# A change to a kernel

A Trainium2 kernel in raw Bass for eight cores. Each change is traced through the code before it is run; then its result is given, and at the end why.

## The inputs

From the reference program:

~~~python
kernel_name = 'mk_conv_seq_d1_conv_nchw256_fca91c'
_drawn_inputs = setup_inputs
def setup_inputs(seed: int = 0):
    np.random.seed(seed)
    _w = jnp.asarray
    def _rec_inputs():
        import jax
        import jax.numpy as jnp
        _gk = jax.random.key(seed)
        x = -0.0002091 + 1 * jax.random.normal(jax.random.fold_in(_gk, 1), (32, 256, 56, 56), jnp.float32)
        return x
    x = _rec_inputs()
    def _L0_conv_setup():
        import jax, jax.numpy as jnp
        import numpy as np
        N, C, H, W = (32, 256, 56, 56)
        COUT = 256
        E = 4
        D = 64
        EPS = 1e-05
        def _batchnorm(x, scale, bias):
            m = jnp.mean(x, axis=(0, 2, 3), keepdims=True)
            v = jnp.var(x, axis=(0, 2, 3), keepdims=True)
            xn = (x - m) * jax.lax.rsqrt(v + EPS)
            return xn * scale[None, :, None, None] + bias[None, :, None, None]
        key = jax.random.key(seed)
        ks = jax.random.split(key, 8)
        x = jax.random.normal(ks[0], (N, C, H, W), dtype=jnp.float32)
        dw_w = jax.random.normal(ks[1], (C, 1, 3, 3), dtype=jnp.float32) * 0.1
        bn1_scale = jnp.ones((C,), jnp.float32)
        bn1_bias = jnp.zeros((C,), jnp.float32)
        proj_w = jax.random.normal(ks[2], (D, C), dtype=jnp.float32) * 0.05
        proj_b = jnp.zeros((D,), jnp.float32)
        prototypes = jax.random.normal(ks[3], (E, D), dtype=jnp.float32) * 0.02
        gamma = jnp.array(1.0, jnp.float32)
        expert_w = jax.random.normal(ks[4], (E, COUT, C), dtype=jnp.float32) * 0.05
        bn2_scale = jnp.ones((COUT,), jnp.float32)
        bn2_bias = jnp.zeros((COUT,), jnp.float32)
        return {'x': x, 'dw_w': dw_w, 'bn1_scale': bn1_scale, 'bn1_bias': bn1_bias, 'proj_w': proj_w, 'proj_b': proj_b, 'prototypes': prototypes, 'gamma': gamma, 'expert_w': expert_w, 'bn2_scale': bn2_scale, 'bn2_bias': bn2_bias}
    _L0_conv_all = _L0_conv_setup()
    _L0_conv_in = {k: v for k, v in _L0_conv_all.items() if k in ('dw_w', 'bn1_scale', 'bn1_bias', 'proj_w', 'proj_b', 'prototypes', 'gamma', 'expert_w', 'bn2_scale', 'bn2_bias', )}
    del _L0_conv_all
    return {
        "x": x,
        "L0_conv_dw_w": _L0_conv_in["dw_w"],
        "L0_conv_bn1_scale": _L0_conv_in["bn1_scale"],
        "L0_conv_bn1_bias": _L0_conv_in["bn1_bias"],
        "L0_conv_proj_w": _L0_conv_in["proj_w"],
        "L0_conv_proj_b": _L0_conv_in["proj_b"],
        "L0_conv_prototypes": _L0_conv_in["prototypes"],
        "L0_conv_gamma": _L0_conv_in["gamma"],
        "L0_conv_expert_w": _L0_conv_in["expert_w"],
        "L0_conv_bn2_scale": _L0_conv_in["bn2_scale"],
        "L0_conv_bn2_bias": _L0_conv_in["bn2_bias"],
    }
def setup_inputs(seed=0):
    import zlib
    import numpy as np
    out = dict(_drawn_inputs(seed))
    spreads = {'L0_conv_bn1_scale': (1.0, 0.2),
     'L0_conv_bn1_bias': (0.0, 0.1),
     'L0_conv_proj_b': (0.0, 0.676),
     'L0_conv_bn2_scale': (1.0, 0.2),
     'L0_conv_bn2_bias': (0.0, 0.1)}
    factors = {}
    for name, (base, spread) in spreads.items():
        noise = np.random.default_rng([zlib.crc32(name.encode()), seed]).standard_normal(out[name].shape)
        drawn = base * np.exp(spread * noise) if base else spread * noise
        out[name] = jnp.asarray(drawn.astype(out[name].dtype))
    for name, factor in factors.items():
        out[name] = (out[name] * factor).astype(out[name].dtype)
    return out
~~~

## The kernel

This version passes the check below. Parts that the changes do not touch are left out, as marked.

~~~python
from contextlib import ExitStack
import numpy as np
import concourse.bass as bass
from concourse import mybir
fp32 = mybir.dt.float32
bf16 = mybir.dt.bfloat16
ALU = mybir.AluOpType
ACT = mybir.ActivationFunctionType
AX = mybir.AxisListType
N, C, H, W = 32, 256, 56, 56
E, D, COUT = 4, 64, 256
EPS = 1e-5
CORES = 8
OWN = COUT // CORES
P = 128
G = C // P
PIX = N * H * W
TAPS = 9
SIDE = 8
POS = SIDE * SIDE
HALO = 2
GRID = H // SIDE
GRID_ROW = GRID * N
COLS = GRID * GRID_ROW
DOWN = COLS - GRID_ROW
SUB = COLS // 4
PAIRS = C // 2
X_SLOTS, STAGE_SLOTS = 4, 4
BANK = 512
TOP = [(r, c) for c in reversed(range(SIDE)) for r in range(HALO)]
LEFT = [(r, c) for c in range(HALO) for r in range(HALO, SIDE)]
INNER = [(r, c) for r in range(HALO, SIDE) for c in range(HALO, SIDE)]
QUAD = P // 4
BASE = TOP + LEFT + INNER
SOURCE = BASE[:QUAD]
BELOW_AT, BASE_AT, BESIDE_AT = 0, QUAD, 3 * QUAD
CORNER_FROM, CORNER_AT, CORNER_STEP = len(TOP) - 4, QUAD // 2, 4
UNUSED = (-1, -1)
WINDOW = [(r + SIDE, c) for r, c in TOP] + [UNUSED] * (QUAD - CORNER_AT) + BASE + [(r, c + SIDE) for r, c in SOURCE]
for _i, (_r, _c) in enumerate(TOP[CORNER_FROM:]):
    WINDOW[CORNER_AT + _i * CORNER_STEP] = (_r + SIDE, _c + SIDE)
LAST_ROW = slice(BELOW_AT, BELOW_AT + len(TOP), 2)
LAST_COL = slice(SOURCE.index((0, 0)), SOURCE.index((SIDE - 1, 0)) + 1)
CORNER_LAST_ROW = slice(WINDOW.index((SIDE, SIDE + 1)), QUAD, 2 * CORNER_STEP)
CORNER_LAST_COL = slice(WINDOW.index((SIDE, SIDE)), QUAD, CORNER_STEP)
LAST_COL_ROWS = [r for r, c in SOURCE[LAST_COL]] + [r for r, c in WINDOW[CORNER_LAST_COL]]
_USED = [w for w in WINDOW if w != UNUSED and max(w) < SIDE + HALO]
assert len(WINDOW) == P and BELOW_AT + len(TOP) == CORNER_AT and len(BASE) == POS
assert set(_USED) == {(r, c) for r in range(SIDE + HALO) for c in range(SIDE + HALO)} and len(_USED) == len(set(_USED))
assert WINDOW[LAST_ROW] == [(SIDE, c) for c in reversed(range(SIDE))] and all(c == 0 for r, c in SOURCE[LAST_COL])
assert WINDOW[CORNER_LAST_ROW] == [(SIDE, SIDE + 1), (SIDE, SIDE)] and all(c == SIDE for r, c in WINDOW[CORNER_LAST_COL])
TERMS = 3
ROW_GROUPS = 4
GROUP_ROWS = TERMS * TAPS
PLACE = POS // ROW_GROUPS * P
BLOCK_PAIRS = 8
BLOCK_CH = 2 * BLOCK_PAIRS
BLOCKS = PAIRS // BLOCK_PAIRS
AT_ONCE = 16
PARTS = POS // AT_ONCE
OF_GROUP = AT_ONCE // ROW_GROUPS
PART_COLS = OF_GROUP * BLOCK_CH
AHEAD = 2
PART_PAIRS = [i for i in range(BLOCK_PAIRS) if i % 3][:PARTS]
PREPARE_AT = 4
KEPT = 192
KEPT_FIRST = 88
SENT = COLS - KEPT
ALL_TILES = PIX // P
SENT_TILES = POS * SENT // P
TILES = 8
TILES_OF = [2, 6] + [TILES] * (SENT_TILES // TILES - 1)
SENT_UNITS = len(TILES_OF)
TILES_OF += [TILES] * ((ALL_TILES - SENT_TILES) // TILES)
TILE_FROM = [sum(TILES_OF[:u]) for u in range(len(TILES_OF) + 1)]
UNITS = len(TILES_OF)
CV_SLOTS = 3
EXPERT_COLS = E * OWN
COLUMNS = EXPERT_COLS + D + E
TILE_AT = BANK // 2
FLUSHES = 16
FLUSH_PAIRS = PAIRS // FLUSHES
BLOCK_ENDS = [33, 65, 86, 95, UNITS]
MEASURED_PER_UNIT = 4
PIECES = 16
PIECE_TILES = ALL_TILES // PIECES
PIECE = PIECE_TILES * OWN
R_SLOTS, RING_SLOTS, LATE_SLOTS = 5, 4, 5
OWN_AT = [2 * FLUSHES + 8 * (i + 1) for i in range(R_SLOTS)]
X_PLACES = R_SLOTS + RING_SLOTS + LATE_SLOTS
PE_PIECES = (2, 4, 6, 9, 11, 14)
OTHER_PIECES = [i for i in range(PIECES) if i not in PE_PIECES]
SCALE_ORDER = [0, 2, 1, 4, 3, 6, 5, 9, 7, 8, 11, 10, 14, 12, 13, 15]
BANK_TILES = [13, 12, 12, 12]
TERM_AT = 32
TAPS_SIZE = 2 * BLOCK_CH * POS
X_SIZE = X_SLOTS * 2 * COLS
EDGE_SIZE = X_SLOTS * 2 * GRID_ROW
KEPT_SIZE = KEPT_FIRST * KEPT
PROD_SIZE = TILES * (EXPERT_COLS + D)
MIXED = ALL_TILES * OWN
LATE_AT = PROD_SIZE + MIXED
KEPT_AT = TAPS_SIZE + X_SIZE + EDGE_SIZE + PLACE // 2
ARENA = max(KEPT_AT + KEPT_SIZE, LATE_AT + LATE_SLOTS * PIECE)
RING = STAGE_SLOTS * COLS
RESID_KEPT = (PAIRS - KEPT_FIRST) * KEPT
# ... lines 107 to 109 left out
def build(nc, x, x_last_row, x_last_col, taps, term_masks, taps_place, bn1s, bn1b, proj, projT, projb, protoT, gamma,
          experts, bn2s, bn2b, x_own, out):
    conv = nc.dram_tensor("conv_scratch", (PAIRS, G * POS, SENT), fp32, kind="Internal").ap()
    conv_kept_dram = nc.dram_tensor("conv_of_last_columns", (PAIRS, G * POS, KEPT), fp32, kind="Internal").ap()
# ... lines 114 to 117 left out
    with ctx:
        def sb(name, shape, dt=fp32):
            return ctx.enter_context(nc.sbuf_tensor(name, shape, dt))
        def sem(name):
            return ctx.enter_context(nc.semaphore(name))
        arena = sb("taps_x_kept_then_mixture", [P, ARENA])
        taps_at = arena[:, 0:TAPS_SIZE].rearrange("p (b c o) -> p b c o", b=2, o=POS)
        x_all = arena[:, TAPS_SIZE:TAPS_SIZE + X_SIZE]
        x_ring = x_all.rearrange("p (s h q) -> p s h q", s=X_SLOTS, h=2)
        x_rows = x_all.rearrange("p (s y q) -> p s y q", s=X_SLOTS, q=GRID_ROW)
        EDGE_AT = TAPS_SIZE + X_SIZE
        edge = arena[0:QUAD, EDGE_AT:EDGE_AT + EDGE_SIZE].rearrange("p (s y n) -> p s y n", s=X_SLOTS, n=N)
        place = arena[:, EDGE_AT + EDGE_SIZE:KEPT_AT].bitcast(bf16).rearrange("p (i k) -> p i k", k=P)
        kept_first = arena[:, KEPT_AT:KEPT_AT + KEPT_SIZE].rearrange("p (c q) -> p c q", q=KEPT)
        mixed = arena[:, PROD_SIZE:LATE_AT]
        mixture = mixed.rearrange("p (t o) -> p t o", o=OWN)
        SQ_AT = TILES * EXPERT_COLS
# ... lines 135 to 142 left out
        def kept_columns(first, count=1):
            where, at = (kept_first, first) if first < KEPT_FIRST else (kept_second, first - KEPT_FIRST)
            return where[:, at:at + count]
        def x_res(i):
            slot = i % X_PLACES
            where, at = (resid, slot) if slot < R_SLOTS else (ring, slot - R_SLOTS)
            if slot >= R_SLOTS + RING_SLOTS:
                where, at = arena[:, LATE_AT:ARENA], slot - R_SLOTS - RING_SLOTS
            return where[:, at * PIECE:(at + 1) * PIECE].rearrange("p (t o) -> p t o", o=OWN)
# ... lines 152 to 158 left out
        proj_rows = sb("projection_rows", [D, C])
        proto_d = sb("prototypes_by_d", [D, E])
        proj_bias = sb("projection_bias", [D, 1])
        from_bias = sb("prototype_minus_bias", [D, E])
        from_bias_sq = sb("prototype_minus_bias_squared", [D, E])
        linear = sb("linear_of_q", [D, E])
        ones = sb("ones", [D, P])
        term_ones = sb("ones_at_terms", [TERMS * TERM_AT, P], bf16)
        shift_terms = sb("shift_in_terms", [TERMS * TERM_AT, BANK_TILES[0], OWN], bf16)
        shift_high = sb("shift_high", [TERMS * TERM_AT, 2, OWN], bf16)
        shift_rest = sb("shift_rest", [TERMS * TERM_AT, 2, OWN])
        ident = sb("identity", [P, P])
        root_of_one = sb("root_of_one", [D, 1])
        constant = sb("constant_of_distance", [P, E])
        gam = sb("gamma_signs", [P, 3])
        mv1 = sb("mean_var_by_position", [P, PAIRS, 2])
        off_mean = sb("off_mean", [P, PAIRS])
        off_mean_sq = sb("off_mean_squared", [P, PAIRS])
        spread = sb("var_about_channel_mean", [P, PAIRS])
        half_mean = sb("mean_of_half_everywhere", [P, P])
        half_col = sb("mean_of_half", [P, G])
        all_mean = sb("mean_of_all_everywhere", [P, P])
        bn1 = sb("bn1_params", [P, 2, G])
        bn2 = sb("bn2_params", [P, 2, OWN])
        mean1, aff1 = sb("mean1", [P, G]), sb("affine1", [P, 2, G])
        var1, root1, inv1, tmp1 = (sb(f"{n}1", [P, G]) for n in ("var_eps", "root", "inverse", "newton"))
        dist = sb("distances", [P, TILES, E])
        q_norm = sb("q_norm", [P, TILES])
        nearest = sb("nearest", [P, TILES])
        beyond = sb("distance_beyond_nearest", [P, TILES, E])
        exps = sb("exps", [P, TILES, E])
        total = sb("exp_total", [P, TILES])
        inv_total = sb("exp_total_inverse", [P, TILES])
        gates = sb("gates", [P, TILES, E])
        st2 = sb("stats2", [P, OWN // 2, len(BLOCK_ENDS), 2, 3])
        mv2 = sb("mean_var2", [P, OWN, 2])
        off2, off2_sq, spread2 = sb("off_mean2", [P, OWN]), sb("off_mean2_sq", [P, OWN]), sb("spread2", [P, OWN])
        mean2, aff2 = sb("mean2", [P, OWN]), sb("affine2", [P, 2, OWN])
        var2, root2, inv2, tmp2 = (sb(f"{n}2", [P, OWN]) for n in ("var_eps", "root", "inverse", "newton"))
        psum = [ctx.enter_context(nc.psum_tensor(f"psum{i}", [P, 4 * BANK], fp32)) for i in range(2)]
        def unit_psum(u):
            return psum[u % 2][:, 0:TILES_OF[u] * TILE_AT].rearrange("p (t c) -> p t c", c=TILE_AT)
        def part_with(p):
            block, i = p // BLOCK_PAIRS + 1, p % BLOCK_PAIRS
            return (block, PART_PAIRS.index(i)) if block < BLOCKS and i in PART_PAIRS else None
        def parts_by(p):
            return sum(part_with(q) is not None for q in range(p + 1))
        def part_places(block, part):
            return taps_at[:, block % 2, :, AT_ONCE * part:AT_ONCE * (part + 1)].rearrange("p c (g i) -> p c g i", g=ROW_GROUPS)
        def part_psum(half, at):
            return (psum[half].rearrange("p (g q) -> p g q", q=BANK)[:, :, at:at + PART_COLS]
                    .rearrange("p g (i c) -> p c g i", i=OF_GROUP))
        place_in, taps_in, params_in = sem("place_loaded"), sem("taps_loaded"), sem("params_loaded")
        terms_ready = sem("tap_terms_ready")
        fold_ready, folded, fold_copied = sem("fold_ready"), sem("folded"), sem("fold_copied")
        placed, placed_act, placed_dve = sem("placed"), sem("placed_kept_by_act"), sem("placed_kept_by_dve")
        x_in = [sem(f"x_loaded{i}") for i in range(X_SLOTS)]
        cleared, cleared_pool, below_copied = sem("outside_cleared"), sem("outside_cleared_by_pool"), sem("below_copied")
        beside_copied, edge_copied = sem("beside_copied"), sem("edge_copied")
        conv_done, conv_kept, conv_measured = sem("conv_done"), sem("conv_kept"), sem("conv_measured")
        conv_out = [sem(f"conv_stored{i}") for i in range(STAGE_SLOTS)]
        aggregated, averages, centred = sem("aggregated"), sem("averages"), sem("centred")
        var_ready, root_ready, norm_ready = sem("var_ready"), sem("root_ready"), sem("norm_ready")
        step_done = sem("vector_step_done")
        cv_in = [sem(f"conv_loaded{i}") for i in range(CV_SLOTS)]
        y_ready, unit_done, squared = sem("y_ready"), sem("unit_done"), sem("squared")
        summed_q, beyond_ready, exp_ready, gated = sem("q_summed"), sem("beyond_ready"), sem("exp_ready"), sem("gated")
        kept_copied, kept_out = sem("kept_copied"), sem("kept_stored")
        x_res_in = [sem(f"x_own_loaded{i}") for i in range(X_PLACES)]
        shifted, scaled, summed, out_ready = sem("x_shifted"), sem("mixture_scaled"), sem("summed"), sem("out_ready")
        ident_cleared, ident_ready, pe_summed, shift_ready = sem("identity_cleared"), sem("identity_ready"), sem("summed_by_pe"), sem("shift_terms_ready")
        out_stored = sem("out_stored")
        N_PARAMS = 10
        X_LOADS = 16 * 7
        block = ctx.enter_context(nc.Block())
        @block.sync
        def _(sp):
            def load_patch(p):
                sp.dma_start(x_ring[BASE_AT:BESIDE_AT, p % X_SLOTS], x[p]).then_inc(x_in[p % X_SLOTS], 16)
            def load_halo(p):
                s, across = p % X_SLOTS, len(TOP) // 2
                for h in range(2):
                    sp.dma_start(x_rows[CORNER_AT:QUAD:CORNER_STEP, s, h * GRID:(h + 1) * GRID - 1, 0:GRID_ROW - N],
                                 x[p, CORNER_FROM:len(TOP), h].rearrange("o (y q) -> o y q", q=GRID_ROW)[:, 1:, N:]
                                 ).then_inc(x_in[s], 16)
                sp.dma_start(x_ring[CORNER_LAST_ROW, s, :, DOWN:COLS - N], x_last_row[p, across - 2:across, :, N:]).then_inc(x_in[s], 16)
                sp.dma_start(x_rows[CORNER_LAST_COL, s, :, GRID_ROW - N:], x_last_col[p, SIDE:]).then_inc(x_in[s], 16)
                sp.dma_start(x_ring[LAST_ROW, s, :, DOWN:], x_last_row[p]).then_inc(x_in[s], 16)
                sp.dma_start(edge[LAST_COL, s], x_last_col[p, 0:SIDE]).then_inc(x_in[s], 16)
            sp.dma_start(tap_rows, taps).then_inc(taps_in, 16)
            sp.dma_start(masks[:, :], term_masks).then_inc(taps_in, 16)
            load_patch(0)
            sp.dma_start(place, taps_place).then_inc(place_in, 16)
            for p in range(1, X_SLOTS):
                load_patch(p)
            for p in range(X_SLOTS):
                if p < X_SLOTS // 2:
                    sp.wait_ge(cleared, p + 1)
                else:
                    sp.wait_ge(cleared_pool, p + 1 - X_SLOTS // 2)
                load_halo(p)
            with nc.allow_non_contiguous_dma(reason="small parameters, once"):
                sp.dma_start(proj_rows[:, :], proj).then_inc(params_in, 16)
                sp.dma_start(proto_d[:, :], protoT).then_inc(params_in, 16)
                sp.dma_start(proj_bias[:, :], projb.rearrange("(p a) -> p a", a=1)).then_inc(params_in, 16)
                sp.dma_start(gam[:, 0:1], gamma.partition_broadcast(P)).then_inc(params_in, 16)
                sp.dma_start(weights[:, :, 0:EXPERT_COLS], experts.rearrange("(g p) n -> p g n", g=G)).then_inc(params_in, 16)
                sp.dma_start(weights[:, :, EXPERT_COLS:EXPERT_COLS + D],
                             projT.rearrange("(g p) n -> p g n", g=G)).then_inc(params_in, 16)
                for i, v in enumerate((bn1s, bn1b)):
                    sp.dma_start(bn1[:, i, :], v.rearrange("(g p) -> p g", g=G)).then_inc(params_in, 16)
                for i, v in enumerate((bn2s, bn2b)):
                    sp.dma_start(bn2[:, i, :], v.partition_broadcast(P)).then_inc(params_in, 16)
            for p in range(PAIRS):
                if p + X_SLOTS < PAIRS:
                    sp.wait_ge(conv_done, p + 1)
                    load_patch(p + X_SLOTS)
                    load_halo(p + X_SLOTS)
                sp.wait_ge(conv_kept, p + 1)
                sp.dma_start(conv[p], stage[:, p % STAGE_SLOTS, 0:SENT]).then_inc(conv_out[p % STAGE_SLOTS], 16)
            for stored in conv_out:
                sp.wait_ge(stored, 16 * (PAIRS // STAGE_SLOTS))
            sp.wait_ge(conv_measured, PAIRS)
            sp.wait_ge(kept_copied, PAIRS)
            def load_conv(u):
                pixels, first = (conv_pixels, 0) if u < SENT_UNITS else (kept_pixels, SENT_TILES)
                sp.dma_start(y[:, u % CV_SLOTS, :, 0:TILES_OF[u] * P],
                             pixels[:, :, (TILE_FROM[u] - first) * P:(TILE_FROM[u + 1] - first) * P]
                             ).then_inc(cv_in[u % CV_SLOTS], 16)
            def load_own(i):
                sp.dma_start(x_res(i), x_own[:, i * PIECE:(i + 1) * PIECE].rearrange("p (t o) -> p t o", o=OWN)
                             ).then_inc(x_res_in[i % X_PLACES], 16)
            for u in range(CV_SLOTS):
                load_conv(u)
            for u in range(UNITS - CV_SLOTS):
                sp.wait_ge(unit_done, u + 1)
                load_conv(u + CV_SLOTS)
                if u % 2 == 0 and u // 2 < FLUSHES:
                    first = u // 2 * FLUSH_PAIRS
                    sp.dma_start(kept_by_position[:, first:first + FLUSH_PAIRS], kept_columns(first, FLUSH_PAIRS)
                                 ).then_inc(kept_out, 16)
                if u == 2 * FLUSHES:
                    sp.wait_ge(kept_out, 16 * FLUSHES)
                if u in OWN_AT:
                    load_own(OWN_AT.index(u))
            sp.wait_ge(unit_done, UNITS)
            for i in range(R_SLOTS, R_SLOTS + RING_SLOTS):
                load_own(i)
            sp.wait_ge(aggregated, PAIRS + 1)
            for i in range(R_SLOTS + RING_SLOTS, X_PLACES):
                load_own(i)
            for i in range(PIECES):
                sp.wait_ge(out_ready, i + 1)
                sp.dma_start(out[:, i * PIECE:(i + 1) * PIECE], mixed[:, i * PIECE:(i + 1) * PIECE]
                             ).then_inc(out_stored, 16)
                if i + X_PLACES < PIECES:
                    load_own(i + X_PLACES)
            sp.wait_ge(out_stored, 16 * PIECES)
        @block.tensor
        def _(pe):
            pe.wait_ge(place_in, 16)
            pe.wait_ge(terms_ready, 1)
            def place_part(block, part, half, at):
                for i in range(AT_ONCE):
                    i, group = divmod(i, ROW_GROUPS)
                    rows, to = slice(32 * group, 32 * group + GROUP_ROWS), group * BANK + at + i * BLOCK_CH
                    done = nc.tensor.matmul(psum[half][:, to:to + BLOCK_CH], place[rows, OF_GROUP * part + i, :],
                                            tap_terms[rows, block * BLOCK_CH:(block + 1) * BLOCK_CH], start=True, stop=True)
                return done
            for part in range(PARTS):
                half, i = divmod(part, PARTS // 2)
                done = place_part(0, part, half, i * PART_COLS)
                if i == PARTS // 2 - 1:
                    done.then_inc(placed, 1)
            pe.wait_ge(placed_act, PARTS // 2)
            pe.wait_ge(placed_dve, PARTS // 2)
            for p in range(PAIRS):
                s, block = p % X_SLOTS, p // BLOCK_PAIRS
                if p >= 2:
                    pe.wait_ge(conv_kept, p - 1)
                    if part_with(p - 2):
                        pe.wait_ge(placed_act, PARTS // 2 + parts_by(p - 2))
                if p % BLOCK_PAIRS == 0:
                    pe.wait_ge(placed_act, PARTS // 2 + parts_by(p - 1))
                pe.wait_ge(below_copied, p + 1)
                pe.wait_ge(beside_copied, p + 1)
                pe.wait_ge(edge_copied, p + 1)
                for j in range(COLS // SUB):
                    for h in range(2):
                        done = nc.tensor.matmul(psum[p % 2][h * POS:(h + 1) * POS, j * BANK:j * BANK + SUB],
                                                taps_at[:, block % 2, 2 * (p % BLOCK_PAIRS) + h, :],
                                                x_ring[:, s, h, j * SUB:(j + 1) * SUB], start=True, stop=True)
                if part_with(p):
                    done = place_part(*part_with(p), p % 2, SUB)
                done.then_inc(conv_done, 1)
            pe.wait_ge(conv_kept, PAIRS)
            pe.wait_ge(fold_ready, 1)
            fold = psum[1][:, 3 * BANK:4 * BANK]
            for g in range(G):
                nc.tensor.matmul(fold[:, g * E:(g + 1) * E], proj_rows[:, g * P:(g + 1) * P], linear[:, :],
                                 start=True, stop=True)
            nc.tensor.matmul(fold[:, G * E:(G + 1) * E], ones[:, :], from_bias_sq[:, :],
                             start=True, stop=True).then_inc(folded, 1)
            pe.wait_ge(aggregated, PAIRS)
            nc.tensor.matmul(psum[0][:, 0:PAIRS], half_mean[:, :], mv1[:, :, 0], start=True, stop=True).then_inc(averages, 1)
            nc.tensor.matmul(psum[1][:, 0:G], mv1[:, :, 0], half_col[:, :], start=True, stop=True)
            pe.wait_ge(centred, 1)
            nc.tensor.matmul(psum[1][:, BANK:BANK + G], spread[:, :], half_col[:, :], start=True, stop=True).then_inc(averages, 1)
            pe.wait_ge(fold_copied, 1)
            for u in range(UNITS):
                pe.wait_ge(y_ready, G * (u + 1))
                if u >= 2:
                    pe.wait_ge(gated, u - 1)
                for t in range(TILES_OF[u]):
                    for g in range(G):
                        done = nc.tensor.matmul(unit_psum(u)[:, t, 0:COLUMNS], y[:, u % CV_SLOTS, g, t * P:(t + 1) * P],
                                                weights[:, g, :], start=g == 0, stop=g == G - 1)
                done.then_inc(unit_done, 1)
            pe.wait_ge(aggregated, PAIRS + 1)
            nc.tensor.matmul(psum[0][:, 0:OWN], all_mean[:, :], mv2[:, :, 0], start=True, stop=True).then_inc(averages, 1)
            pe.wait_ge(centred, 2)
            nc.tensor.matmul(psum[1][:, 0:OWN], all_mean[:, :], spread2[:, :], start=True, stop=True).then_inc(averages, 1)
            pe.wait_ge(ident_ready, 1)
            for k, i in enumerate(PE_PIECES):
                pe.wait_ge(x_res_in[i % X_PLACES], 16 * (i // X_PLACES + 1))
                pe.wait_ge(scaled, SCALE_ORDER.index(i) + 1)
                pe.wait_ge(shift_ready, 1)
                if k >= 2:
                    pe.wait_ge(out_ready, PE_PIECES[k - 2] + 1)
                first = 0
                for bank, n in enumerate(BANK_TILES):
                    there = psum[k % 2][:, bank * BANK:bank * BANK + n * OWN]
                    at = i * PIECE_TILES + first
                    nc.tensor.matmul(there, ident[:, :], mixed[:, at * OWN:(at + n) * OWN], start=True, stop=False)
                    nc.tensor.matmul(there, ident[:, :], x_res(i)[:, first:first + n].rearrange("p t o -> p (t o)"),
                                     start=False, stop=False)
                    done = nc.tensor.matmul(there, term_ones[:, :], shift_terms[:, 0:n, :].rearrange("p t o -> p (t o)"),
                                            start=False, stop=True)
                    first += n
                done.then_inc(pe_summed, 1)
        @block.gpsimd
        def _(pool):
            for i in range(X_SLOTS // 2, X_SLOTS):
                nc.gpsimd.memset(x_ring[0:QUAD, i], 0.0)
                nc.gpsimd.memset(edge[:, i], 0.0).then_inc(cleared_pool, 1)
            nc.gpsimd.memset(ident[:, :], 0.0).then_inc(ident_cleared, 1)
            pool.wait_ge(ident_cleared, 1)
            nc.gpsimd.affine_select(out=ident[:, :], in_=ident[:, :], compare_op=ALU.not_equal, fill=1.0, base=0,
                                    pattern=[[-1, P]], channel_multiplier=1).then_inc(ident_ready, 1)
            def copy_edge(p):
                if p >= AHEAD + 1:
                    pool.wait_ge(kept_copied, p - AHEAD)
                pool.wait_ge(x_in[p % X_SLOTS], X_LOADS * (p // X_SLOTS + 1))
                nc.gpsimd.tensor_copy(x_rows[BESIDE_AT:P, p % X_SLOTS, :, GRID_ROW - N:],
                                      edge[:, p % X_SLOTS]).then_inc(edge_copied, 1)
            pool.wait_ge(ident_ready, 1)
            for p in range(AHEAD):
                copy_edge(p)
                pool.wait_ge(edge_copied, p + 1)
            for p in range(PAIRS):
                if p + AHEAD < PAIRS:
                    copy_edge(p + AHEAD)
                    pool.wait_ge(edge_copied, p + AHEAD + 1)
                pool.wait_ge(conv_kept, p + 1)
                nc.gpsimd.tensor_copy(kept_columns(p)[:, 0], stage[:, p % STAGE_SLOTS, SENT:COLS]).then_inc(kept_copied, 1)
            pool.wait_ge(norm_ready, 2)
            for i in OTHER_PIECES:
                pool.wait_ge(x_res_in[i % X_PLACES], 16 * (i // X_PLACES + 1))
                own = x_res(i)
                nc.gpsimd.tensor_tensor(own, own, aff2[:, 1, :].unsqueeze(1).broadcast_to([P, PIECE_TILES, OWN]),
                                        ALU.add).then_inc(shifted, 1)
        @block.scalar
        def _(act):
            def copy_below(p):
                act.wait_ge(x_in[p % X_SLOTS], X_LOADS * (p // X_SLOTS + 1))
                nc.scalar.activation(x_ring[BELOW_AT:BELOW_AT + len(TOP), p % X_SLOTS, :, 0:DOWN],
                                     x_ring[BASE_AT:BASE_AT + len(TOP), p % X_SLOTS, :, GRID_ROW:], ACT.Copy
                                     ).then_inc(below_copied, 1)
            for p in range(AHEAD):
                copy_below(p)
                if p == 0:
                    act.wait_ge(placed, 1)
                    for part in range(PARTS // 2):
                        nc.scalar.activation(part_places(0, part), part_psum(0, part * PART_COLS), ACT.Copy).then_inc(placed_act, 1)
            for p in range(PAIRS):
                if p + AHEAD < PAIRS:
                    copy_below(p + AHEAD)
                act.wait_ge(conv_done, p + 1)
                if part_with(p):
                    nc.scalar.activation(part_places(*part_with(p)), part_psum(p % 2, SUB), ACT.Copy).then_inc(placed_act, 1)
                if p >= STAGE_SLOTS:
                    act.wait_ge(conv_out[p % STAGE_SLOTS], 16 * (p // STAGE_SLOTS))
                    act.wait_ge(kept_copied, p - STAGE_SLOTS + 1)
                    act.wait_ge(conv_measured, p - STAGE_SLOTS + 1)
                nc.scalar.activation(stage[:, p % STAGE_SLOTS].rearrange("p (j q) -> p j q", q=SUB),
                                     psum[p % 2][:, :].rearrange("p (j q) -> p j q", q=BANK)[:, :, 0:SUB],
                                     ACT.Copy).then_inc(conv_kept, 1)
            nc.scalar.activation(root_of_one[:, :], ones[:, 0:1], ACT.Sqrt)
            act.wait_ge(var_ready, 1)
            nc.scalar.activation(root1[:, :], var1[:, :], ACT.Sqrt).then_inc(root_ready, 1)
            def make_y(u):
                s = u % CV_SLOTS
                act.wait_ge(cv_in[s], 16 * (u // CV_SLOTS + 1))
                for g in range(G):
                    here = y[:, s, g, 0:TILES_OF[u] * P]
                    nc.scalar.activation(here, here, ACT.Relu, bias=aff1[:, 1, g:g + 1],
                                         scale=aff1[:, 0, g:g + 1]).then_inc(y_ready, 1)
            act.wait_ge(norm_ready, 1)
            make_y(0)
            for u in range(UNITS):
                if u + 1 < UNITS:
                    make_y(u + 1)
                act.wait_ge(unit_done, u + 1)
                if u >= 1:
                    act.wait_ge(summed_q, u)
                nc.scalar.activation(squares[:, 0:TILES_OF[u]], unit_psum(u)[:, :, EXPERT_COLS:EXPERT_COLS + D], ACT.Square).then_inc(squared, 1)
                act.wait_ge(beyond_ready, u + 1)
                n = TILES_OF[u]
                nc.scalar.activation(exps[:, 0:n], beyond[:, 0:n], ACT.Exp, scale=gam[:, 2:3]).then_inc(exp_ready, 1)
            nc.scalar.activation(root_of_one[:, :], ones[:, 0:1], ACT.Sqrt)
            act.wait_ge(var_ready, 2)
            nc.scalar.activation(root2[:, :], var2[:, :], ACT.Sqrt).then_inc(root_ready, 1)
            for i in range(PIECES):
                if i not in PE_PIECES:
                    act.wait_ge(summed, OTHER_PIECES.index(i) + 1)
                    piece = mixed[:, i * PIECE:(i + 1) * PIECE]
                    nc.scalar.activation(piece, piece, ACT.Relu).then_inc(out_ready, 1)
                    continue
                k = PE_PIECES.index(i)
                act.wait_ge(pe_summed, k + 1)
                split = i * PIECE + BANK_TILES[0] * OWN
                rest = BANK_TILES[1] * OWN
                nc.scalar.activation(mixed[:, i * PIECE:split], psum[k % 2][:, 0:BANK_TILES[0] * OWN], ACT.Relu)
                nc.scalar.activation(mixed[:, split:(i + 1) * PIECE].rearrange("p (j q) -> p j q", q=rest),
                                     psum[k % 2][:, BANK:].rearrange("p (j q) -> p j q", q=BANK)[:, :, 0:rest],
                                     ACT.Relu).then_inc(out_ready, 1)
        @block.vector
        def _(dve):
            steps = [0]
            def step(instruction):
                instruction.then_inc(step_done, 1)
                steps[0] += 1
                dve.wait_ge(step_done, steps[0])
            for i in range(X_SLOTS // 2):
                nc.vector.memset(x_ring[0:QUAD, i], 0.0)
                nc.vector.memset(edge[:, i], 0.0).then_inc(cleared, 1)
            nc.vector.memset(ones[:, :], 1.0)
            dve.wait_ge(taps_in, 32)
            step(nc.vector.tensor_copy(tap_high[:, 0], tap_rows))
            step(nc.vector.tensor_tensor(tap_rest[:, 0], tap_rows, tap_high[:, 0], ALU.subtract))
            step(nc.vector.tensor_copy(tap_high[:, 1], tap_rest[:, 0]))
            nc.vector.tensor_tensor(tap_rest[:, 1], tap_rest[:, 0], tap_high[:, 1], ALU.subtract)
            step(nc.vector.tensor_scalar(tap_chosen[:, 0], tap_high[:, 0], masks[:, 0:1], None, ALU.mult))
            step(nc.vector.scalar_tensor_tensor(tap_chosen[:, 1], tap_high[:, 1], masks[:, 1:2], tap_chosen[:, 0], ALU.mult, ALU.add))
            nc.vector.scalar_tensor_tensor(tap_terms[:, :], tap_rest[:, 1], masks[:, 2:3], tap_chosen[:, 1], ALU.mult, ALU.add
                                           ).then_inc(terms_ready, 1)
            def copy_beside(p):
                s = p % X_SLOTS
                dve.wait_ge(x_in[s], X_LOADS * (p // X_SLOTS + 1))
                nc.vector.tensor_copy(x_rows[BESIDE_AT:P, s, :, 0:GRID_ROW - N],
                                      x_rows[BASE_AT:BASE_AT + QUAD, s, :, N:]).then_inc(beside_copied, 1)
            dve.wait_ge(placed, 2)
            for part in range(PARTS // 2):
                nc.vector.tensor_copy(part_places(0, PARTS // 2 + part), part_psum(1, part * PART_COLS)).then_inc(placed_dve, 1)
            for p in range(AHEAD):
                copy_beside(p)
            def prepare():
# ... lines 526 to 541 left out
            for p in range(PAIRS):
                if p + AHEAD < PAIRS:
                    copy_beside(p + AHEAD)
                dve.wait_ge(conv_kept, p + 1)
                for j in range(COLS // SUB):
                    done = nc.vector.bn_stats(st1[:, p % STAGE_SLOTS, 6 * j:6 * (j + 1)],
                                              stage[:, p % STAGE_SLOTS, j * SUB:(j + 1) * SUB])
# ... lines 549 to 553 left out
            def about_mean(n, off, off_sq, spread_of, mv, mean_everywhere):
                step(nc.vector.tensor_tensor(off, mv[:, :, 0], mean_everywhere, ALU.subtract))
                step(nc.vector.tensor_tensor(off_sq, off, off, ALU.mult))
                nc.vector.tensor_tensor(spread_of, off_sq, mv[:, :, 1], ALU.add).then_inc(centred, 1)
            def normalise(n, var, mean, var_eps, root, inverse, newton, aff, params):
                nc.vector.tensor_scalar(var_eps, var, EPS, None, ALU.add).then_inc(var_ready, 1)
                dve.wait_ge(root_ready, n)
                step(nc.vector.reciprocal(inverse, root))
                step(nc.vector.tensor_tensor(newton, inverse, inverse, ALU.mult))
                step(nc.vector.tensor_tensor(newton, newton, var_eps, ALU.mult))
                step(nc.vector.tensor_scalar(newton, newton, -0.5, 1.5, ALU.mult, ALU.add))
                step(nc.vector.tensor_tensor(inverse, inverse, newton, ALU.mult))
                step(nc.vector.tensor_tensor(aff[:, 0, :], inverse, params[:, 0, :], ALU.mult))
                step(nc.vector.tensor_tensor(newton, mean, aff[:, 0, :], ALU.mult))
                nc.vector.tensor_tensor(aff[:, 1, :], params[:, 1, :], newton, ALU.subtract).then_inc(norm_ready, 1)
# ... lines 569 to 580 left out
            def measure(count):
                done = None
                for b, k in to_measure[:count]:
                    first, end = blocks[b]
                    done = nc.vector.bn_stats(st2[:, k, b].rearrange("p h s -> p (h s)"),
                                              mixture[:, TILE_FROM[first]:TILE_FROM[end], 2 * k:2 * k + 2])
                del to_measure[:count]
                return done
            for u in range(UNITS):
                here, n = unit_psum(u), TILES_OF[u]
                def by_tile(a):
                    return a[:, 0:n].unsqueeze(2).broadcast_to([P, n, E])
# ... lines 593 to 610 left out
                step(nc.vector.tensor_reduce(out=mixture[:, TILE_FROM[u]:TILE_FROM[u + 1], :],
                                             in_=prod[:, 0:n].rearrange("p t e o -> p t o e"), axis=AX.X, op=ALU.add))
            to_measure += [(len(blocks) - 1, k) for k in range(OWN // 2)]
            step(measure(len(to_measure)))
            for o in range(OWN):
                done = nc.vector.bn_aggr(mv2[:, o, :], st2[:, o // 2, :, o % 2, :])
# ... lines 617 to 623 left out
            def scale(i):
                piece = mixture[:, i * PIECE_TILES:(i + 1) * PIECE_TILES, :]
                nc.vector.tensor_tensor(piece, piece, aff2[:, 0, :].unsqueeze(1).broadcast_to([P, PIECE_TILES, OWN]),
                                        ALU.mult).then_inc(scaled, 1)
# ... lines 628 to 640 left out
            for k, i in enumerate(OTHER_PIECES):
                ahead = OTHER_PIECES[min(k + 1, len(OTHER_PIECES) - 1)]
                while ahead in to_scale:
                    scale(to_scale.pop(0))
# ... lines 645 to 648 left out
def places():
    at = np.zeros((P, POS // ROW_GROUPS, P), np.float32)
    for o in range(POS):
        part, group, i = o // AT_ONCE, o % AT_ONCE // OF_GROUP, o % OF_GROUP
        for t in range(TAPS):
            k = WINDOW.index((o // SIDE + t // 3, o % SIDE + t % 3))
            for term in range(TERMS):
                at[32 * group + term * TAPS + t, OF_GROUP * part + i, k] = 1.0
    return at.astype(mybir.dt.np(bf16))
def term_masks():
    at = np.zeros((ROW_GROUPS, 32, TERMS), np.float32)
    for term in range(TERMS):
        at[:, term * TAPS:(term + 1) * TAPS, term] = 1.0
    return at.reshape(P, TERMS)
def kernel(**inputs):
# ... lines 664 to 667 left out
    padded = np.pad(x, ((0, 0), (0, 0), (1, 1), (1, 1))).reshape(N, G, P, H + 2, W + 2).transpose(2, 1, 3, 4, 0)
    ends = SIDE * (GRID - 1) + 1
    patches = np.stack([padded[:, :, r:r + ends:SIDE, c:c + ends:SIDE] for r, c in BASE], axis=1)
    last_row = np.stack([padded[:, :, H, c:c + ends:SIDE] for c in reversed(range(SIDE))], axis=1)
    last_col = np.stack([np.pad(padded, ((0, 0), (0, 0), (0, SIDE), (0, 0), (0, 0)))[:, :, r:r + ends:SIDE, W]
                         for r in LAST_COL_ROWS], axis=1)
    by_patch = x.reshape(N, C, GRID, SIDE, GRID, SIDE).transpose(1, 3, 5, 2, 4, 0).reshape(C, POS, COLS)
    by_patch = np.concatenate([by_patch[:, :, :SENT].reshape(C, -1), by_patch[:, :, SENT:].reshape(C, -1)],
                              axis=1).reshape(C, ALL_TILES, P)
# ... lines 677 to 679 left out
    shared = {
        "x": patches.reshape(PAIRS, POS, G, COLS), "x_last_row": last_row.reshape(PAIRS, SIDE, G, GRID_ROW),
        "x_last_col": last_col.reshape(PAIRS, len(LAST_COL_ROWS), G * GRID, N),
        "taps": taps.reshape(P, C), "term_masks": term_masks(), "taps_place": places(),
        "bn1s": arr["bn1_scale"], "bn1b": arr["bn1_bias"],
# ... lines 685 to 688 left out
    def own(core):
        mine = slice(core * OWN, (core + 1) * OWN)
        laid = {
            "experts": arr["expert_w"][:, mine].transpose(2, 0, 1).reshape(C, EXPERT_COLS),
            "bn2s": arr["bn2_scale"][mine], "bn2b": arr["bn2_bias"][mine],
            "x_own": by_patch[mine].transpose(2, 1, 0).reshape(P, MIXED),
        }
        return {k: np.ascontiguousarray(v) for k, v in laid.items()}
    laid = [{**shared, **own(core)} for core in range(CORES)]
    nc = bacc.Bacc("TRN2", target_bir_lowering=False, num_devices=CORES)
    args = {k: nc.dram_tensor(f"in_{k}", v.shape, mybir.dt.from_np(v.dtype), kind="ExternalInput").ap()
            for k, v in laid[0].items()}
    out = nc.dram_tensor("out", (P, MIXED), fp32, kind="ExternalOutput").ap()
# ... lines 702 to 707 left out
    columns = np.concatenate([whole[:, :POS * SENT].reshape(COUT, POS, SENT),
                              whole[:, POS * SENT:].reshape(COUT, POS, KEPT)], axis=2)
    images = columns.reshape(COUT, SIDE, SIDE, GRID, GRID, N).transpose(5, 0, 3, 1, 4, 2)
    return np.ascontiguousarray(images).reshape(N, COUT, H, W)
~~~

## The check

Each version is built for the chip and then run in the instruction-level simulator with its race detector on. The run must end, and the outputs must be finite and agree with the reference within bounds. A version can fail by a data race, a semaphore race, a deadlock, NaN or inf, wrong values, a read of memory that it has not written, or a refusal by the build. The simulator fills memory that was never written with NaN and refuses most reads of bytes that still belong to an earlier tile. The race detector takes semaphore waits and drains, with what follows from them, as order. Queue order serves between TensorE's matmuls and transposes, except in the row-tile case below; on another engine it does not order a compute instruction's write after an earlier compute instruction's read, whatever the distance. It also counts as data races, when nothing orders them, two engines on one PSUM bank and 32-partition quadrant, reads included; two matmuls from different row tiles of one tiling mode into one bank and quadrant; and two Pool instructions in which different Q7 cores both read or both write the same 16 partitions, the cores being counted from each operand's start partition. A wait on an engine's compute instruction covers its earlier compute instructions. Most reads of SBUF or PSUM bytes last written under another tensor's name are refused, padding included.

## Change 1, to the kernel above

~~~diff
--- before.py
+++ after.py
@@ -214,6 +214,7 @@
         placed, placed_act, placed_dve = sem("placed"), sem("placed_kept_by_act"), sem("placed_kept_by_dve")
         x_in = [sem(f"x_loaded{i}") for i in range(X_SLOTS)]
         cleared, cleared_pool, below_copied = sem("outside_cleared"), sem("outside_cleared_by_pool"), sem("below_copied")
+        below_copied_pool = sem("below_copied_by_pool")
         beside_copied, edge_copied = sem("beside_copied"), sem("edge_copied")
         conv_done, conv_kept, conv_measured = sem("conv_done"), sem("conv_kept"), sem("conv_measured")
         conv_out = [sem(f"conv_stored{i}") for i in range(STAGE_SLOTS)]
@@ -230,21 +231,21 @@
         out_stored = sem("out_stored")
         N_PARAMS = 10
         X_LOADS = 16 * 7
+        def load_halo(queue, p):
+            s, across = p % X_SLOTS, len(TOP) // 2
+            for h in range(2):
+                queue.dma_start(x_rows[CORNER_AT:QUAD:CORNER_STEP, s, h * GRID:(h + 1) * GRID - 1, 0:GRID_ROW - N],
+                             x[p, CORNER_FROM:len(TOP), h].rearrange("o (y q) -> o y q", q=GRID_ROW)[:, 1:, N:]
+                             ).then_inc(x_in[s], 16)
+            queue.dma_start(x_ring[CORNER_LAST_ROW, s, :, DOWN:COLS - N], x_last_row[p, across - 2:across, :, N:]).then_inc(x_in[s], 16)
+            queue.dma_start(x_rows[CORNER_LAST_COL, s, :, GRID_ROW - N:], x_last_col[p, SIDE:]).then_inc(x_in[s], 16)
+            queue.dma_start(x_ring[LAST_ROW, s, :, DOWN:], x_last_row[p]).then_inc(x_in[s], 16)
+            queue.dma_start(edge[LAST_COL, s], x_last_col[p, 0:SIDE]).then_inc(x_in[s], 16)
         block = ctx.enter_context(nc.Block())
         @block.sync
         def _(sp):
             def load_patch(p):
                 sp.dma_start(x_ring[BASE_AT:BESIDE_AT, p % X_SLOTS], x[p]).then_inc(x_in[p % X_SLOTS], 16)
-            def load_halo(p):
-                s, across = p % X_SLOTS, len(TOP) // 2
-                for h in range(2):
-                    sp.dma_start(x_rows[CORNER_AT:QUAD:CORNER_STEP, s, h * GRID:(h + 1) * GRID - 1, 0:GRID_ROW - N],
-                                 x[p, CORNER_FROM:len(TOP), h].rearrange("o (y q) -> o y q", q=GRID_ROW)[:, 1:, N:]
-                                 ).then_inc(x_in[s], 16)
-                sp.dma_start(x_ring[CORNER_LAST_ROW, s, :, DOWN:COLS - N], x_last_row[p, across - 2:across, :, N:]).then_inc(x_in[s], 16)
-                sp.dma_start(x_rows[CORNER_LAST_COL, s, :, GRID_ROW - N:], x_last_col[p, SIDE:]).then_inc(x_in[s], 16)
-                sp.dma_start(x_ring[LAST_ROW, s, :, DOWN:], x_last_row[p]).then_inc(x_in[s], 16)
-                sp.dma_start(edge[LAST_COL, s], x_last_col[p, 0:SIDE]).then_inc(x_in[s], 16)
             sp.dma_start(tap_rows, taps).then_inc(taps_in, 16)
             sp.dma_start(masks[:, :], term_masks).then_inc(taps_in, 16)
             load_patch(0)
@@ -256,7 +257,7 @@
                     sp.wait_ge(cleared, p + 1)
                 else:
                     sp.wait_ge(cleared_pool, p + 1 - X_SLOTS // 2)
-                load_halo(p)
+                load_halo(sp, p)
             with nc.allow_non_contiguous_dma(reason="small parameters, once"):
                 sp.dma_start(proj_rows[:, :], proj).then_inc(params_in, 16)
                 sp.dma_start(proto_d[:, :], protoT).then_inc(params_in, 16)
@@ -273,7 +274,6 @@
                 if p + X_SLOTS < PAIRS:
                     sp.wait_ge(conv_done, p + 1)
                     load_patch(p + X_SLOTS)
-                    load_halo(p + X_SLOTS)
                 sp.wait_ge(conv_kept, p + 1)
                 sp.dma_start(conv[p], stage[:, p % STAGE_SLOTS, 0:SENT]).then_inc(conv_out[p % STAGE_SLOTS], 16)
             for stored in conv_out:
@@ -341,6 +341,7 @@
                 if p % BLOCK_PAIRS == 0:
                     pe.wait_ge(placed_act, PARTS // 2 + parts_by(p - 1))
                 pe.wait_ge(below_copied, p + 1)
+                pe.wait_ge(below_copied_pool, p + 1)
                 pe.wait_ge(beside_copied, p + 1)
                 pe.wait_ge(edge_copied, p + 1)
                 for j in range(COLS // SUB):
@@ -411,14 +412,18 @@
                 pool.wait_ge(x_in[p % X_SLOTS], X_LOADS * (p // X_SLOTS + 1))
                 nc.gpsimd.tensor_copy(x_rows[BESIDE_AT:P, p % X_SLOTS, :, GRID_ROW - N:],
                                       edge[:, p % X_SLOTS]).then_inc(edge_copied, 1)
+                nc.gpsimd.tensor_copy(x_ring[BELOW_AT:BELOW_AT + len(TOP), p % X_SLOTS, 1, 0:DOWN],
+                                      x_ring[BASE_AT:BASE_AT + len(TOP), p % X_SLOTS, 1, GRID_ROW:]).then_inc(below_copied_pool, 1)
             pool.wait_ge(ident_ready, 1)
             for p in range(AHEAD):
                 copy_edge(p)
                 pool.wait_ge(edge_copied, p + 1)
+                pool.wait_ge(below_copied_pool, p + 1)
             for p in range(PAIRS):
                 if p + AHEAD < PAIRS:
                     copy_edge(p + AHEAD)
                     pool.wait_ge(edge_copied, p + AHEAD + 1)
+                    pool.wait_ge(below_copied_pool, p + AHEAD + 1)
                 pool.wait_ge(conv_kept, p + 1)
                 nc.gpsimd.tensor_copy(kept_columns(p)[:, 0], stage[:, p % STAGE_SLOTS, SENT:COLS]).then_inc(kept_copied, 1)
             pool.wait_ge(norm_ready, 2)
@@ -431,8 +436,8 @@
         def _(act):
             def copy_below(p):
                 act.wait_ge(x_in[p % X_SLOTS], X_LOADS * (p // X_SLOTS + 1))
-                nc.scalar.activation(x_ring[BELOW_AT:BELOW_AT + len(TOP), p % X_SLOTS, :, 0:DOWN],
-                                     x_ring[BASE_AT:BASE_AT + len(TOP), p % X_SLOTS, :, GRID_ROW:], ACT.Copy
+                nc.scalar.activation(x_ring[BELOW_AT:BELOW_AT + len(TOP), p % X_SLOTS, 0, 0:DOWN],
+                                     x_ring[BASE_AT:BASE_AT + len(TOP), p % X_SLOTS, 0, GRID_ROW:], ACT.Copy
                                      ).then_inc(below_copied, 1)
             for p in range(AHEAD):
                 copy_below(p)
@@ -453,6 +458,8 @@
                 nc.scalar.activation(stage[:, p % STAGE_SLOTS].rearrange("p (j q) -> p j q", q=SUB),
                                      psum[p % 2][:, :].rearrange("p (j q) -> p j q", q=BANK)[:, :, 0:SUB],
                                      ACT.Copy).then_inc(conv_kept, 1)
+                if p + X_SLOTS < PAIRS:
+                    load_halo(act, p + X_SLOTS)
             nc.scalar.activation(root_of_one[:, :], ones[:, 0:1], ACT.Sqrt)
             act.wait_ge(var_ready, 1)
             nc.scalar.activation(root1[:, :], var1[:, :], ACT.Sqrt).then_inc(root_ready, 1)
~~~

### Trace

1. The hunks in order.
   - Semaphore list: one new name, `below_copied_pool`.
   - `load_halo` moves out of the `sync` block to build level and takes a `queue`. Its six DMAs write `x_rows`/`x_ring` slot `p % 4` and `edge` slot `p % 4`, and increment `x_in[s]`.
   - SP prologue: calls `load_halo(sp, p)` for p = 0..3.
   - SP main loop: drops `load_halo(p + X_SLOTS)` and keeps `load_patch`.
   - PE: an added wait on `below_copied_pool` at `p + 1`.
   - Pool: a second copy in `copy_edge`, for half 1 of the rows below, with waits in the prologue and loop.
   - ACT `copy_below`: half 0 only.
   - ACT main loop: `load_halo(act, p + X_SLOTS)` after the `conv_kept` activation.

2. Names and semaphore space. `load_halo` uses `x_rows`, `x_ring`, `edge`, `x`, `x_last_row`, `x_last_col` and `x_in`, all bound before its definition. The printed semaphores come to about 69 with the new one. The Trainium skill's overview gives 256 per core. No SBUF is added.

3. The shapes of the split copy. GRID_ROW = 7*32 = 224, COLS = 1568, DOWN = 1344. The destination `[0:16, s, 1, 0:1344]` and source `[32:48, s, 1, 224:1568]` both hold 16 x 1344 fp32. ACT does the same with index 0. Together they cover exactly the old `:` over both halves. Both Pool operands are in SBUF, and ACT reads and writes SBUF. Source and destination partitions do not overlap.

4. Is the moved halo ordered after the readers of its slot? The old order was SP's `wait_ge(conv_done, p + 1)`. That wait stays on SP for the patch only. On ACT, iteration p has `act.wait_ge(conv_done, p + 1)` ahead of the activation, and the DMA is issued later in the same stream, so it goes out after the wait.
   - For p = 0, halo 4 writes slot 0 after conv 0 has read it.
   - For p = 60, halo 64 writes slot 0 after conv 60.
   - The last is p = 123, giving halo 127 into slot 3.
   The DMA is not ordered after the completion of the `conv_kept` activation in front of it, but that activation touches `stage` and PSUM, never the halo bytes.

5. Does `conv_done` also cover the reader of `edge`? Pool's edge copy p reads `edge[:, s]`. PE waits on `edge_copied` at `p + 1` before conv p, so `conv_done` at p + 1 follows that read. The writes of halo p into the same bytes are covered too, because every copier waits for `X_LOADS * (p // 4 + 1)`.

6. Do two queues feeding one `x_in[s]` make a wait ambiguous? A round is 16 from the patch on SP and 96 from the halo, 112 in all. Round 1 of slot 0 needs 224. Neither queue can begin round 1 before `conv_done` reaches 1, which needs `below_copied`, `below_copied_pool`, `beside_copied` and `edge_copied` at 1. Each of these follows its engine's wait for 112. Thus round-1 increments cannot help meet a round-0 wait, and each threshold is a full sum. The Trainium skill's DMA page warns that transfers sharing a semaphore can meet an intermediate count early; only the complete total is awaited here.

7. Can ACT block on its own loads? `copy_below(p + 2)` in iteration p waits for pair p + 2, whose halo ACT issued in iteration p - 2. At p = 2 that is halo 4, issued at p = 0. For p = 0 and 1 the pairs are 2 and 3, loaded by SP's prologue. The patch for p + 2 is issued by SP in iteration p - 2 after `conv_done` p - 1; SP's preceding wait is `conv_kept` p - 2, already passed by ACT. There is no self-wait.

8. Does a cycle run through Pool? Pool iteration p does copies for p + 2, needing `x_in` of p + 2, hence ACT iteration p - 2. That iteration needs conv p - 2, whose Pool copies were made in Pool iteration p - 4, plus `kept_copied` at p - 5, made by Pool iteration p - 6. DVE's `copy_beside(p + 2)` likewise needs ACT iteration p - 2, while that iteration needs `conv_measured` at p - 5. Each of these chains comes back to its own engine at a lower p. At the end, p = 126 and 127 make no copies and load no halo. The remaining chain is the usual `conv_kept` one.

9. The Q7 rule, pairwise. The edge copy reads partitions 0-31 with cores 0 and 1 and writes 96-127 with cores 0 and 1, counted from each operand's start. The new copy has core 0 alone: it reads 32-47 and writes 0-15. Nothing separates them. Their reads (0-31 against 32-47) do not meet, nor do their writes (96-127 against 0-15). Partitions 0-15 are read by one and written by the other, but both by core 0 and in different columns (`edge` against `x_ring`).

10. The new copy beside the kept copy is the sharper case. The kept copy reads `stage` on all partitions, so core 2 reads 32-47, which core 0 reads in the new copy. Before it stands `pool.wait_ge(below_copied_pool, p + AHEAD + 1)`, with value 3 at p = 0. In the other direction, `copy_edge(3)` begins with `wait_ge(kept_copied, 1)`, and in general `copy_edge(q)` waits for q - 2, the kept copy just issued. `copy_edge(2)` has no kept copy before it, and `copy_edge(1)` is closed by the prologue waits. The memsets on 0-31 precede the `ident_ready` wait. These pairs are all separated.

11. Do the new copy's bytes collide with others? The last-row load takes columns 1344 onward on even partitions of 0-15; the copy takes 0-1343. The corner loads are on 16-31. DVE's memset of slots 0 and 1 reaches Pool through `cleared`, SP's halo and the full `x_in`. DVE reads 32-63 alongside Pool, read against read. On reuse, Pool's write for p + 4 follows its `x_in` wait, whose patch and halo both follow conv p. ACT and Pool write disjoint halves.

12. Does PE see both halves? It waits for both counts at `p + 1` before any matmul of pair p. With Pool's two copies in order, count p + 1 means exactly pair p's copy. The later reuse of `arena` for the mixture lies behind `conv_kept`, hence behind all these copies.

13. DMA on ACT: the Trainium skill's DMA page names SP and ACT as the HWDGE issuers, and these are plain fp32 copies. Destinations and sources are as on SP, with contiguous last dims outside the small-parameter section, so no new permission is needed. The left-out lines (parts of `prepare` and the vector loop, some allocations) are not decisive here.

14. Weighing: no fault was found. The riskiest access is Pool's new read of partitions 32-47 next to the all-partition kept copy; `pool.wait_ge(below_copied_pool, p + AHEAD + 1)` closes it one way and `pool.wait_ge(kept_copied, p - AHEAD)` the other. The moved halo is held by ACT's `conv_done` wait. The version should pass.

Verdict before the run: it passes the check (chance of passing: 91 in 100).

### Result

The version passed the check. It also gave the right result on a Trainium2 chip.

## Why change 1 passed

A near version failed with a data race:

~~~text
RaceCondition: Serialization hazard (Pool instruction with Q7 core 0 reading SBUF partitions 32-47 then Pool instruction with Q7 core 2 reading SBUF partitions 32-47): the earlier instruction is Pool instruction #17 and engine Pool is only synchronized with Pool instructions through #16 when the current instruction issues; two Q7 cores both reading, or both writing, the same 16 SBUF partitions at the same time can corrupt data and hang the Pool engine (seen on trn2 hardware). Make the Pool engine wait for the earlier instruction's completion before it issues the current one.
Earlier instruction:
[cut]
~~~

From that version to this one:

~~~diff
--- before.py
+++ after.py
@@ -419,8 +419,10 @@
                 copy_edge(p)
                 pool.wait_ge(edge_copied, p + 1)
+                pool.wait_ge(below_copied_pool, p + 1)
             for p in range(PAIRS):
                 if p + AHEAD < PAIRS:
                     copy_edge(p + AHEAD)
                     pool.wait_ge(edge_copied, p + AHEAD + 1)
+                    pool.wait_ge(below_copied_pool, p + AHEAD + 1)
                 pool.wait_ge(conv_kept, p + 1)
                 nc.gpsimd.tensor_copy(kept_columns(p)[:, 0], stage[:, p % STAGE_SLOTS, SENT:COLS]).then_inc(kept_copied, 1)
~~~

The place most easily broken is the new Pool copy of the rows below. It reads `x_ring[BASE_AT:BASE_AT + len(TOP), ...]`, partitions 32-47, as a 16-partition operand, so core 0 reads them. The kept copy reads `stage` on all 128 partitions, so core 2 reads 32-47. The rule is in the message: two Q7 cores may not both read the same 16 partitions unless Pool has waited for the earlier instruction.

Between the two copies the near version waited only on `conv_kept` and on `edge_copied`, whose copy stands just before the new one. That fits the message: Pool synchronized through #16, the unsynchronized earlier instruction #17. In Pool's code only the new copy reads 32-47 with core 0, and the next core-2 read of them after it is a kept copy; the first such pair is pair 2's copy from `copy_edge(2)` and the kept copy of pair 0. `pool.wait_ge(conv_kept, p + 1)` covers pair 0's copy through PE's wait, not pair 2's.

Here `pool.wait_ge(below_copied_pool, p + AHEAD + 1)` asks for 3 at p = 0 and closes that. Backwards, `pool.wait_ge(kept_copied, p - AHEAD)` holds the next new copy behind the last kept copy.

The moved halo is safe by code: ACT passes `act.wait_ge(conv_done, p + 1)` before issuing it, and PE's wait on `below_copied_pool` puts Pool's read of the slot before that count.

The trace in hindsight. The forecast was right, and for the right cause: step 10 named the pair of copies and both waits that separate them, which is the pair the near version's message reports.

One phrase is false. Step 8: "p = 126 and 127 make no copies"; Pool still makes a kept copy in each, and only the copies for p + 2 stop.

The result settles the open points of steps 4 to 8 and 11, the moved halo and the shared `x_in`, for the checker; the chip run gave the right values. Step 13 set the left-out lines aside without resting on them.

To carry over. To carry over: when a Pool copy on a few partitions is added beside Pool copies on all partitions, count the Q7 cores from each operand's start, and check that Pool waits on the completion of the new copy or of a later Pool compute instruction, or drains, since a wait on the Pool instruction before it does not cover it.
